# A change to a kernel

A Trainium2 kernel in raw Bass. Each change is traced through the code before it is run; then its result is given, and at the end why.

## The inputs

The reference program's inputs, by name, type and shape:

~~~text
L0_attn_a_X: float32 [8, 256, 128]
L0_attn_a_Wq: float32 [128, 256]
L0_attn_a_Wk: float32 [128, 256]
L0_attn_a_Wv: float32 [128, 256]
L0_attn_a_Wo: float32 [256, 128]
L0_attn_a_lambda_q1: float32 [16, 8]
L0_attn_a_lambda_k1: float32 [16, 8]
L0_attn_a_lambda_q2: float32 [16, 8]
L0_attn_a_lambda_k2: float32 [16, 8]
L0_attn_a_rms_scale: float32 [16]
L0_attn_b_Wq: float32 [128, 128]
L0_attn_b_Wk: float32 [128, 128]
L0_attn_b_Wv: float32 [128, 128]
L0_attn_b_Wo: float32 [128, 128]
L0_ffn_fc1_A: float32 [32, 128, 64]
L0_ffn_fc1_B: float32 [32, 64, 512]
L0_ffn_fc2_A: float32 [32, 512, 64]
L0_ffn_fc2_B: float32 [32, 64, 128]
L0_ffn_fc1_logits: float32 [32]
L0_ffn_fc2_logits: float32 [32]
~~~

## The kernel

This version passes the check below. Parts that the changes do not touch are left out, as marked.

~~~python
from contextlib import ExitStack
import numpy as np
import concourse.bass as bass
from concourse import mybir
F32 = mybir.dt.float32
BF16 = mybir.dt.bfloat16
I32 = mybir.dt.int32
ALU = mybir.AluOpType
ACT = mybir.ActivationFunctionType
AX = mybir.AxisListType.X
P = 128
SEQS, SEQ, D = 8, 256, 128
TILES = SEQS * SEQ // P
FIRST = 1
# ... lines 15 to 20 stand in the diff
PRIMS, R = 32, 64
KR = PRIMS * R // P
LN_EPS = 1e-5
RMS_EPS = 1e-5
LIN_EPS = 1e-12
LAMBDA_INIT = 0.8
SCALE = float(1.0 / np.sqrt(DH))
# ... lines 28 to 34 left out
TILE_ROWS = 64
SROWS = TERMS * DH
XROWS = SROWS + SHIFT_ROWS
GMAPS = 16
HMAPS = GMAPS // 2
GROUPS = SEQS * MAPS // GMAPS
UMAPS = 4
UNITS = SEQS * MAPS // UMAPS
UPG = GMAPS // UMAPS
UPS = MAPS // UMAPS
SLOTS = 16
BANKS_U = 3
PROBS = 4
L_SHIFT, L_EXP, L_PV, L_OT = 4, 6, 8, 9
L_DEN, L_DIFF, L_SQ, L_MS, L_ROOT, L_NORM, L_OPT, L_OPROJ, L_STAT = 16, 17, 19, 19, 20, 21, 22, 23, 23
def live(index, count):
    return not isinstance(index, int) or 0 <= index < count
def past(value):
    return not isinstance(value, int) or value > 0
def hybrid_kernel(nc, X, Wq, Wk, Wv, Wo, lq1, lk1, lq2, lk2, rms_scale, bWq, bWk, bWv, bWo,
# ... lines 55 to 57 left out
    parts_dram = nc.dram_tensor("qk_parts", (SEQS, 2, COMPS + 1, P, SEQ), BF16, kind="Internal").ap()
    with ExitStack() as ctx:
        def sb(name, shape, dt=F32):
            return ctx.enter_context(nc.sbuf_tensor(name, shape, dt))
        def sem(name):
            return ctx.enter_context(nc.semaphore(name))
        ps = ctx.enter_context(nc.psum_tensor("ps", [P, 8, 512], F32))
        xs = sb("xs", [P, TILES, D])
# ... lines 66 to 71 left out
        eps = sb("eps", [P, 1])
# ... lines 73 to 79 left out
        wqkv = sb("wqkv", [P, 3, 2 * D])
        wqk = sb("wqk", [P, 2, 2, P])
        wo_raw = sb("wo_raw", [P, 2, D])
        wo = sb("wo", [P, 2, D])
        rms_col = sb("rms_col", [P, 1])
        wb_raw = sb("wb_raw", [P, 4, D])
        wbT = sb("wbT", [P, 4, D])
# ... lines 87 to 99 left out
        w2 = sb("w2", [P, FCH, D])
        values = sb("values", [P, TILES, HEADS, DV + 1])
        xn1 = sb("xn1", [P, 2, TPS, D])
        xnT1 = sb("xnT1", [P, 2, SEQ])
        qk_parts = sb("qk_parts_sb", [P, 2, 2, COMPS, SEQ], BF16)
# ... lines 105 to 107 left out
        stacks = sb("stacks", [P, 4, 2, HMAPS, SEQ], BF16)
        arena = sb("arena", [P, 20992])
        def carve(at, shape, dt=F32, parts=P):
            n = int(np.prod(shape))
            words = n if dt == F32 else n // 2
            ap = arena[0:parts, at:at + words]
            if dt != F32:
                ap = ap.bitcast(dt)
            names = "abcdef"[:len(shape)]
            if len(shape) > 1:
                ap = ap.rearrange(f"p ({' '.join(names)}) -> p {' '.join(names)}",
                                  **{k: s for k, s in zip(names[1:], shape[1:])})
            return ap, at + words
        a1, at = carve(0, (PRIMS * R,))
        b1, at = carve(at, (KR, F))
        a2, at = carve(at, (FCH, PRIMS, R))
# ... lines 124 to 129 stand in the diff
        rden, at = carve(at, (TPS, MAPS))
        rden2, at = carve(at, (TPS, HEADS))
        o1, at = carve(at, (TPS, HEADS, DV))
        o2, at = carve(at, (TPS, HEADS, DV))
        o_n, at = carve(at, (TPS, HEADS, DV))
        msum, at = carve(at, (TPS * HEADS,))
        mrms, at = carve(at, (TPS * HEADS,))
        oT, at = carve(at, (TPS, 2, P))
# ... lines 138 to 146 left out
        def load_table(act, function):
            column = next(junk_columns)
            nc.scalar.activation(junk[:, column:column + 1], eps[:], function)
# ... lines 150 to 194 left out
        def load_stack(eng, g, slot):
            half = slot % 2
            seq = g // 2
            row = GMAPS * SEQ
            whole = parts_dram[seq, half]
            for w, (q_at, k_at) in enumerate(WINDOWS):
                for h in range(2):
                    src = bass.AP(whole.tensor, whole.offset + q_at * P * SEQ + h * HMAPS * SEQ,
                                  [[row, 2 * DH], [(k_at - q_at) * P * SEQ, 2], [1, HMAPS * SEQ]])
                    first = TILE_ROWS * h + 2 * DH * w
                    eng.dma_start(stacks[first:first + 2 * DH, slot].rearrange("p s m t -> p s (m t)"), src)\
# ... lines 206 to 208 left out
        def token_moments(dve, tick, tile, n, stats_sem, aggr_sem, k, first=0, at=0):
            if past(k):
                dve.wait_ge(aggr_sem, first + 2 * k)
# ... lines 212 to 220 left out
            dve.wait_ge(aggr_sem, first + 2 * k + 1)
            nc.vector.tensor_scalar(moments[:, bass.ds(tile, n), :], moments_new[:, at:at + n, :], 1.0, None,
                                    op0=ALU.mult).then_inc(aggr_sem, 1)
# ... lines 224 to 238 left out
        def scale_factors_scalar(act, slot):
            for i in FACTORS[slot][0]:
                if scaled_by_scalar(i):
# ... lines 242 to 244 left out
                    nc.scalar.activation(a2T[:, (i - 4) % 4, :], ps[:, FT_BANK + i % 2, :], ACT.Copy,
                                         scale=mix_col[:, 1, i - 4:i - 3]).then_inc(fT_done_act, 1)
        def scale_factors_vector(dve, slot):
            for i in FACTORS[slot][0]:
                if i < 4:
                    dve.wait_ge(fT_ps, i + 1)
                    nc.vector.tensor_tensor(
# ... lines 252 to 254 left out
                        op=ALU.mult).then_inc(fT_done, 1)
                elif not scaled_by_scalar(i):
# ... lines 257 to 259 left out
                    nc.vector.tensor_scalar(a2T[:, (i - 4) % 4, :], ps[:, FT_BANK + i % 2, :],
                                            mix_col[:, 1, i - 4:i - 3], None,
                                            op0=ALU.mult).then_inc(fT_done, 1)
        def factors_tensor(pe, slot):
            def factor_transposes(i):
# ... lines 265 to 270 left out
                for j in range(4):
                    if i < 4:
                        c = 4 * i + j
                        src = a1[:, c * P:(c + 1) * P]
                    else:
                        src = a2[:, j, 2 * (i - 4):2 * (i - 3)].rearrange("p k r -> p (k r)")
# ... lines 277 to 354 left out
        def project_gpsimd(pool):
            nc.gpsimd.memset(eps[:], LN_EPS).then_inc(eps_done, 1)
# ... lines 357 to 375 left out
            for b in range(SEQS):
                for side in range(2):
                    pool.wait_ge(mid_done, 2 * b + side + 1)
                    nc.gpsimd.tensor_tensor(part_of(b % 2, side, 2), halves(qk_rest[:, b % 2, side, :]),
                                            part_of(b % 2, side, 1), op=ALU.subtract).then_inc(low_done, 1)
        def project_scalar(act):
            act.wait_ge(eps_done, 1)
            load_log_exp(act)
            for i in range(4):
# ... lines 385 to 392 left out
                nc.scalar.activation(log_var[:, c], moments[:, c, 1], ACT.Ln, bias=eps[:, 0:1]).then_inc(log_done, 1)
                act.wait_ge(log_done, i + 1)
                nc.scalar.activation(rstd[:, c], log_var[:, c], ACT.Exp, scale=-0.5).then_inc(rstd_done, 1)
            def columns(b):
                act.wait_ge(xT_done, b + 1)
                nc.scalar.copy(xnT1[:, b % 2, :], ps[:, X_BANK, 0:SEQ]).then_inc(xnT_done, 1)
            columns(0)
            for b in range(SEQS):
# ... lines 401 to 404 left out
                for side in range(2):
                    act.wait_ge(proj_done, 3 * b + side + 1)
                    nc.scalar.copy(part_of(b % 2, side, 0), halves(proj_bank(b, side))).then_inc(high_done, 1)
# ... lines 408 to 413 left out
                if b == 0:
                    for i in range(2):
                        act.wait_ge(s_lg, 2)
                        nc.scalar.activation(lg_exp[:, i, :], logits[:, i, :], ACT.Exp,
                                             bias=lg_negmax[:, i:i + 1],
# ... lines 419 to 426 left out
            nc.scalar.copy(wbT[:].rearrange("p a b -> p (a b)"), ps[:, X_BANK, :]).then_inc(wbT_done, 1)
        def project_vector(dve):
# ... lines 429 to 435 left out
            def rows(b):
# ... lines 437 to 445 left out
            def split(b):
                for side in range(2):
# ... lines 448 to 450 left out
                    nc.vector.tensor_tensor(
                        halves(qk_rest[:, b % 2, side, :]), halves(proj_bank(b, side)),
                        part_of(b % 2, side, 0), op=ALU.subtract).then_inc(rest_done, 1)
# ... lines 454 to 464 left out
            for i in range(2):
                nc.vector.tensor_reduce(out=lg_negmax[:, i:i + 1], in_=logits[:, i, :], axis=AX, op=ALU.max,
                                        negate=True).then_inc(s_lg, 1)
            def mixing_weights():
# ... lines 469 to 471 left out
                for i in range(2):
                    nc.vector.tensor_scalar(mix[:, i, :], lg_exp[:, i, :], lg_inv[:, i:i + 1], None,
                                            op0=ALU.mult).then_inc(s_mix, 1)
# ... lines 475 to 479 left out
            def lambdas():
                dve.wait_ge(small_in, 16 * 9)
                for i in range(2):
                    nc.vector.tensor_tensor(lam_prod[:, i, :], lam_in[:, 2 * i, :], lam_in[:, 2 * i + 1, :],
                                            op=ALU.mult).then_inc(lam_mul, 1)
                for i in range(2):
                    dve.wait_ge(lam_mul, i + 1)
                    nc.vector.tensor_reduce(out=lam_sum[:, i, :],
                                            in_=lam_prod[:, i, :].rearrange("p (h d) -> p h d", d=DH),
                                            axis=AX, op=ALU.add).then_inc(s_lam, 1)
            def output_weights():
                dve.wait_ge(s_lame, 1)
                nc.vector.scalar_tensor_tensor(out=lam[:], in0=lam_exp[:, 0, :], scalar=LAMBDA_INIT,
                                               in1=lam_exp[:, 1, :], op0=ALU.add, op1=ALU.subtract)\
                    .then_inc(s_lam, 1)
                dve.wait_ge(rms_in, 16 * P // DV)
                nc.vector.tensor_scalar(wo[:], wo_raw[:], rms_col[:, 0:1], 1.0 - LAMBDA_INIT,
                                        op0=ALU.mult, op1=ALU.mult).then_inc(wo_done, 1)
            for b in range(SEQS):
                split(b)
                if b + 2 < SEQS:
                    rows(b + 2)
# ... lines 502 to 512 left out
        def project_tensor(pe):
# ... lines 514 to 528 left out
            for b in range(SEQS):
# ... lines 530 to 532 left out
                for side in range(2):
                    bank_free(b, side)
                    for c in range(2):
                        last = nc.tensor.matmul(proj_bank(b, side)[:, c * SEQ:(c + 1) * SEQ],
# ... lines 537 to 549 left out
            last.then_inc(wbT_ps, 1)
            pe.wait_ge(wbT_done, 1)
            pe.wait_ge(rest_done, 2 * SEQS)
            pe.wait_ge(v_done, SEQS)
        cleared = sem("cleared")
        shift_in = [[sem(f"shift_in{i}{h}") for h in range(2)] for i in range(4)]
# ... lines 556 to 561 stand in the diff
        exp_done = sem("exp_done")
        masked = sem("masked")
        pv_done = sem("pv_done")
        ot_copied = sem("ot_copied")
        ott_done = sem("ott_done")
        o_copied = sem("o_copied")
        rden_done = sem("rden_done")
        post = sem("post")
        sq_done = sem("sq_done")
        ms_raw = sem("ms_raw")
        ms_log = sem("ms_log")
        normed = sem("normed")
        nT_done = sem("nT_done")
        oT_done = sem("oT_done")
        oproj_done = sem("oproj_done")
        resid_done = sem("resid_done")
# ... lines 578 to 584 stand in the diff
            for it in range(UNITS // SLOTS):
                for j in range(SLOTS):
                    emit(it, j)
                    if it == 0 and j <= HEAD_SLOTS:
                        head(j)
            for j in range(L_STAT - UPS + 1):
                amid(j)
                emit(UNITS // SLOTS, j)
        def unit(it, j, lag):
            return SLOTS * it + j - lag
        def group(it, j, lag):
# ... lines 596 to 605 stand in the diff
                sp.wait_ge(shift_lo, g + 1)
                for h in range(2):
                    for part in range(SHIFT_ROWS):
                        row = TILE_ROWS * h + SROWS + part
                        sp.dma_start(stacks[row:row + 1, slot, 0],
                                     shift[HMAPS * h:HMAPS * (h + 1), slot % 2, part, :])\
                          .then_inc(shift_in[slot][h], 16)
            store_shift(0, 0)
            load_stack(sp, 3, 3)
            for it in range(GROUPS // 4 - 1):
                for k in range(4):
                    g = 4 * it + k
                    store_shift(g + 1, (k + 1) % 4)
                    sp.wait_ge(scoredT, BANKS_U * UPG * (g + 1))
                    load_stack(sp, g + 4, k)
            for g in range(GROUPS - 4, GROUPS - 1):
                store_shift(g + 1, (g + 1) % 4)
        def attend_gpsimd(pool, amid):
            def normalise(it, j):
                b = seq(it, j, L_NORM)
                if (j - L_NORM) % UPS == 0 and live(b, SEQS):
                    pool.wait_ge(root, FIRST + b + 1)
                    nc.gpsimd.tensor_tensor(
# ... lines 629 to 634 stand in the diff
                n = unit(it, j, L_EXP)
                if live(n, UNITS):
                    r = (j - L_EXP) % PROBS
                    for s in range(BANKS_U):
                        pool.wait_ge(exp_done, BANKS_U * n + s + 1)
                        carry_wait(pool, tick_pool)
                        if s < 2:
                            diag = probs[:, r, s, :].rearrange("p (m q) -> p m q", m=2)[:, :, 0:P]
                        else:
                            diag = probs[:, r, s, :].rearrange("p (m q) -> p m q", m=UMAPS)
# ... lines 645 to 653 stand in the diff
                    v = (j - L_DEN) // UPS % 2
                    num = o_sb[:, v].rearrange("p t (h c) d -> p (t h) c d", c=2)
                    inv = rden.rearrange("p t (h c) -> p (t h) c", c=2)
                    pool.wait_ge(rden_done, b + 1)
                    if past(b):
                        pool.wait_ge(post, FIRST + 4 * b)
                        pool.wait_ge(normed, FIRST + b)
                    nc.gpsimd.tensor_tensor(rden2, rden.rearrange("p t (h c) -> p t h c", c=2)[:, :, :, 1],
                                            lam[:].unsqueeze(1).to_broadcast([P, TPS, HEADS]),
                                            op=ALU.mult).then_inc(post, 1)
                    nc.gpsimd.tensor_tensor(o1.rearrange("p t h d -> p (t h) d"), num[:, :, 0, 0:DV],
                                            inv[:, :, 0:1].to_broadcast([P, TPS * HEADS, DV]),
                                            op=ALU.mult).then_inc(post, 1)
                b = seq(it, j, L_DIFF)
                if (j - L_DIFF) % UPS == 0 and live(b, SEQS):
                    v = (j - L_DIFF) // UPS % 2
                    num = o_sb[:, v].rearrange("p t (h c) d -> p (t h) c d", c=2)
                    pool.wait_ge(post, FIRST + 4 * b + 1)
                    nc.gpsimd.tensor_tensor(
                        o2.rearrange("p t h d -> p (t h) d"), num[:, :, 1, 0:DV],
                        rden2.rearrange("p t h -> p (t h)").unsqueeze(2).to_broadcast([P, TPS * HEADS, DV]),
# ... lines 675 to 686 stand in the diff
                n = unit(it, j, L_EXP)
                g = group(it, j, L_SHIFT)
                if live(n, UNITS):
                    r = (j - L_EXP) % PROBS
                    if past(n - PROBS + 1):
# ... lines 692 to 708 stand in the diff
                    act.wait_ge(pv_done, n + 1)
# ... lines 710 to 731 stand in the diff
                    nc.scalar.activation(mrms, msum, ACT.Exp, scale=-0.5).then_inc(root, 1)
            def columns(it, j):
# ... lines 734 to 749 stand in the diff
                if slot == HEAD_SLOTS - 1:
                    act.wait_ge(acc_done, FGROUPS)
                    nc.scalar.copy(w2[:].rearrange("p a b -> p (a b)"), ps[:, ACC_BANK, :]).then_inc(w12_done, 1)
            turns(act, emit, amid, head)
# ... lines 754 to 773 stand in the diff
                if (j - L_MS) % UPS == 0 and live(b, SEQS):
                    dve.wait_ge(sq_done, b + 1)
                    if past(b):
                        dve.wait_ge(root, FIRST + b)
                    nc.vector.tensor_reduce(out=msum, in_=o_n.rearrange("p t h d -> p (t h) d"), axis=AX,
                                            op=ALU.add).then_inc(ms_raw, 1)
            def emit(it, j):
                n = unit(it, j, 0)
                if live(n, UNITS):
                    uu, gs = j % UPG, j // UPG % 2
# ... lines 784 to 805 stand in the diff
                if (j - L_DEN) % UPS == 0 and live(b, SEQS):
                    v = (j - L_DEN) // UPS % 2
                    dve.wait_ge(o_copied, UPS * (b + 1))
                    if past(b):
                        dve.wait_ge(post, FIRST + 4 * b)
                    nc.vector.reciprocal(rden, o_sb[:, v, :, :, DV]).then_inc(rden_done, 1)
                b = seq(it, j, L_STAT)
                if (j - L_STAT) % UPS == 0 and live(b, SEQS):
                    dve.wait_ge(resid_done, FIRST + b + 1)
                    token_moments(dve, tick_dve, TPS * b, TPS, st2_done, mom2_done, b, FIRST)
            def head(slot):
                if slot < HEAD_SLOTS:
                    scale_factors_vector(dve, SEQS + slot)
                if slot == HEAD_SLOTS:
                    scaled_wait(dve, FGROUPS - 1)
                    nc.vector.memset(ps[:, O_BANK:O_BANK + 2, 0:SEQ], 0.0).then_inc(cleared, 1)
            turns(dve, emit, amid, head)
        def attend_tensor(pe, amid):
            pe.sem_inc(nT_done, FIRST)
            def scores_wait(it, j, s):
                n = unit(it, j, 0)
                slot = j // UPG % 4
# ... lines 828 to 841 stand in the diff
                    if m == UMAPS - 1:
                        last.then_inc(scored, 1)
                else:
                    nc.tensor.matmul(bank[:, m * SEQ:(m + 1) * SEQ], q[:, m0 + 2 * s - 2 + m, P:SEQ],
                                     k[:, m0 + 2 * s - 2 + m, :], start=(m == 0), stop=False,
                                     skip_group_check=True)
# ... lines 848 to 854 stand in the diff
            def shifted_wait(it, j, s):
                n = unit(it, j, L_EXP)
                jj = j - L_EXP
# ... lines 858 to 865 stand in the diff
                jj = j - L_EXP
                if not live(unit(it, j, L_EXP), UNITS):
# ... lines 868 to 874 stand in the diff
                    if m == 1:
                        last.then_inc(scoredT, 1)
                else:
                    last = nc.tensor.matmul(bank[:, m * P:(m + 1) * P], k[:, m0 + m, P:SEQ],
                                            q[:, m0 + m, P:SEQ], start=True, stop=True)
                    if m == UMAPS - 1:
# ... lines 881 to 895 left out
            def weigh_values(it, j, t):
                n = unit(it, j, L_PV)
                jj = j - L_PV
                p, r, tile = jj % PROBS, jj % 2, TPS * seq(it, j, L_PV) + t
                if t == 0:
                    if not past(n):
# ... lines 902 to 911 stand in the diff
                        nc.tensor.matmul(ps[32 * m:32 * m + DV + 1, O_BANK + r, 0:SEQ], values[:, tile, head, :],
                                         probs[:, p, m // 2, m % 2 * SEQ:m % 2 * SEQ + SEQ],
                                         start=True, stop=False, skip_group_check=True)
                    else:
                        last = nc.tensor.matmul(ps[32 * m:32 * m + DV + 1, O_BANK + r, P:SEQ],
                                                values[:, tile, head, :], probs[:, p, 2, m * P:(m + 1) * P],
# ... lines 918 to 920 left out
            def emit(it, j):
                both(it, j, 0)
                if live(unit(it, j, L_PV), UNITS):
                    for t in range(TPS):
                        weigh_values(it, j, t)
                g = group(it, j, L_SHIFT)
                if (j - L_SHIFT) % UPG == 0 and live(g, GROUPS):
# ... lines 928 to 938 stand in the diff
                both(it, j, 1)
                both(it, j, 2)
# ... lines 941 to 984 stand in the diff
                if slot < HEAD_SLOTS:
                    factors_tensor(pe, SEQS + slot)
            turns(pe, emit, amid, head)
        BT = 4
        BLOCKS = TILES // BT
        SPB = BT // TPS
        at = 0
        hT, at = carve(at, (2, FCH, BT * P))
        f_xn, at = carve(at, (2, BT, D))
        f_xnT, at = carve(at, (2, BT * P))
# ... lines 995 to 998 left out
        def block_log(act, S, *blocks):
            for k in blocks:
                c = slice(BT * k, BT * k + BT)
                nc.scalar.activation(log_var[:, c], moments[:, c, 1], ACT.Ln, bias=eps[:, 0:1]).then_inc(S["log"], 1)
        def block_rstd(act, S, *blocks):
            for k in blocks:
                c = slice(BT * k, BT * k + BT)
                act.wait_ge(S["log"], k + 1)
                nc.scalar.activation(rstd[:, c], log_var[:, c], ACT.Exp, scale=-0.5).then_inc(S["rstd"], 1)
        def block_shift(dve, S, *blocks):
            for k in blocks:
                c = slice(BT * k, BT * k + BT)
                dve.wait_ge(S["rstd"], k + 1)
                nc.vector.scalar_tensor_tensor(out=shift_ln[:, c], in0=moments[:, c, 0], scalar=-1.0,
                                               in1=rstd[:, c], op0=ALU.mult, op1=ALU.mult).then_inc(S["ln"], 1)
        def normed_rows(act, out_tile, tile):
            return nc.scalar.activation(out_tile, xs[:, tile, :], ACT.Identity, bias=shift_ln[:, bass.ds(tile, 1)],
                                        scale=rstd[:, bass.ds(tile, 1)])
# ... lines 1017 to 1023 left out
        def feed_columns_scalar(act, S, k):
# ... lines 1025 to 1027 left out
            nc.scalar.copy(f_xnT[:, k % 2, :], ps[:, k % 2, :]).then_inc(S["xnT"], 1)
# ... lines 1029 to 1035 left out
        def feed_residual_vector(dve, S, k):
            x4 = xs[:, BT * k:BT * k + BT, :].rearrange("p t d -> p (t d)")
            dve.wait_ge(S["down"], k + 1)
            nc.vector.tensor_tensor(x4, ps[:, 6 + k % 2, :], x4, op=ALU.add).then_inc(S["res"], 1)
# ... lines 1040 to 1056 left out
        def feed_down_tensor(pe, S, k):
# ... lines 1058 to 1060 left out
            for t in range(BT):
                for c in range(FCH):
                    last = nc.tensor.matmul(ps[:, 6 + k % 2, t * D:(t + 1) * D],
# ... lines 1064 to 1073 left out
        EG = 3
        at = feed_end
        xn, at = carve(at, (2, TPS, D))
        xnT, at = carve(at, (2, TPS * P))
        low, at = carve(at, (2, TPS, 2 * D))
        phi, at = carve(at, (2, TPS, 2 * D))
        vb, at = carve(at, (2, TPS, D))
        kv, at = carve(at, (2, TPS, E1, D))
        prod, at = carve(at, (2, E1, D))
        nd, at = carve(at, (2, TPS, E1, HEADS))
        inv, at = carve(at, (2, TPS, HEADS))
        o, at = carve(at, (2, TPS, D))
        oT_l, at = carve(at, (2, TPS * P))
# ... lines 1087 to 1100 left out
        def linear_gpsimd(pool, amid):
            pool.sem_inc(L["oraw"], FIRST)
            def emit(it, u):
                b, w = 2 * it + u - BACK, (u - BACK) % 2
                if live(b, SEQS):
                    pool.wait_ge(L["inv"], b + 1)
                    if past(b - 1):
                        pool.wait_ge(L["oT"], FIRST + b - 1)
# ... lines 1109 to 1113 left out
                    pool.wait_ge(L["oraw"], FIRST + b + 1)
# ... lines 1115 to 1134 left out
        def linear_scalar(act, amid):
            def emit(it, u):
# ... lines 1137 to 1145 left out
                if live(b, SEQS):
                    for t in range(TPS):
# ... lines 1148 to 1150 left out
                        nc.scalar.activation(low[:, w, t, :], ps[:, 1 + t, 0:2 * D], ACT.Relu,
                                             scale=-1.0).then_inc(L["neg"], 1)
                        if past(b - 1):
                            act.wait_ge(L["kv"], 2 * TPS * (b - 1))
                        nc.scalar.copy(vb[:, w, t, :], ps[:, 1 + t, 2 * D:3 * D]).then_inc(L["v"], 1)
# ... lines 1156 to 1159 left out
                if live(b, SEQS):
# ... lines 1161 to 1163 left out
                    nc.scalar.copy(xnT[:, u, :], ps[:, 0, 0:TPS * P]).then_inc(L["xnT"], 1)
                b, w = 2 * it + u - BACK, (u - BACK) % 2
                if live(b, SEQS):
                    act.wait_ge(L["oT"], FIRST + b + 1)
                    if past(b - 1):
                        act.wait_ge(L["out"], FIRST + b - 1)
                    nc.scalar.copy(oT_l[:, w, :], ps[:, 7, 0:TPS * P]).then_inc(L["oTs"], 1)
            slots(act, emit, amid)
        def linear_vector(dve, amid):
            def weigh(it, u, i):
                b, w = 2 * it + u - SUM, (u - SUM) % 2
                if live(b, SEQS):
# ... lines 1176 to 1179 left out
                    nc.vector.tensor_tensor(
# ... lines 1181 to 1183 left out
                        op=ALU.mult).then_inc(L["prod"], 1)
            def sum_width(it, u, t):
                b, w = 2 * it + u - SUM, (u - SUM) % 2
                if live(b, SEQS):
                    dve.wait_ge(L["prod"], 2 * EG * b + EG * (t + 1))
                    if past(b - 1):
                        dve.wait_ge(L["oraw"], FIRST + b - 1)
                    nc.vector.tensor_reduce(
                        out=nd[:, w, t].rearrange("p e h -> p (e h)"),
                        in_=prod[:, t].rearrange("p e (h d) -> p (e h) d", d=DH), axis=AX,
                        op=ALU.add).then_inc(L["nd"], 1)
            def elu(it, u, t):
                b, w = 2 * it + u - PROJ, (u - PROJ) % 2
                if live(b, SEQS):
# ... lines 1198 to 1201 left out
                    nc.vector.scalar_tensor_tensor(
                        out=phi[:, w, t, :], in0=ps[:, 1 + t, 0:2 * D], scalar=0.0,
                        in1=low[:, w, t, :], op0=ALU.max, op1=ALU.add).then_inc(L["phi"], 1)
            def emit(it, u):
# ... lines 1206 to 1219 left out
                if live(b, SEQS):
                    dve.wait_ge(L["out"], FIRST + b + 1)
                    x2 = xs[:, bass.ds(2 * b, 2), :].rearrange("p t d -> p (t d)")
# ... lines 1223 to 1227 left out
        def linear_tensor(pe, amid):
            pe.sem_inc(L["out"], FIRST)
            pe.sem_inc(L["oT"], FIRST)
            def running_sums(it, u, i):
                b, w = 2 * it + u - SUM, (u - SUM) % 2
                if live(b, SEQS):
# ... lines 1234 to 1237 left out
                    bank = ps[:, 3 + (2 * EG * w + i) % 4, 0:EG * D]
                    rows = kv[:, w, t, EG * e:EG * e + EG, :].rearrange("p e d -> p (e d)")
                    last = nc.tensor.matmul(bank, upto[:], rows, start=True, stop=(t == 0))
                    if t == 1:
                        rows = kv[:, w, 0, EG * e:EG * e + EG, :].rearrange("p e d -> p (e d)")
                        last = nc.tensor.matmul(bank, ones[:], rows, start=False, stop=True)
                    last.then_inc(L["pre"], 1)
            def emit(it, u):
# ... lines 1246 to 1267 left out
                if live(b, SEQS):
# ... lines 1269 to 1273 left out
                    last.then_inc(L["oT"], 1)
# ... lines 1275 to 1284 left out
        with nc.Block() as block:
# ... lines 1286 to 1296 left out
            def _(act):
                def amid_attend(slot):
                    if slot == TAIL - 3:
                        act.wait_ge(mom2_done, FIRST + 2 * SPB * 3)
# ... lines 1301 to 1320 left out
                def amid_linear(slot):
                    if slot == 0:
                        act.wait_ge(mom2_done, FIRST + 2 * SEQS)
# ... lines 1324 to 1372 left out
            @block.vector
            def _(dve):
                def amid_attend(slot):
                    if slot == TAIL - 2:
                        dve.wait_ge(scoredT, BANKS_U * UNITS)
# ... lines 1378 to 1403 left out
            @block.tensor
            def _(pe):
                def amid_attend(slot):
                    if slot == TAIL - 1:
                        pe.wait_ge(maxed, BANKS_U * UNITS)
                        feed_transpose_tensor(pe, F1, 0)
# ... lines 1410 to 1416 stand in the diff
                        pe.wait_ge(o_copied, UNITS)
                        feed_down_tensor(pe, F1, 0)
                        feed_up_tensor(pe, F1, 2)
                def amid_linear(slot):
                    if slot == 0:
                        pe.wait_ge(resid_done, FIRST + SEQS)
# ... lines 1423 to 1461 left out
_OUTS = [((SEQS, SEQ, D), 'float32')]
def kernel(**inputs):
# ... lines 1464 to 1469 left out
    for name in _INS:
        a = _np.ascontiguousarray(inputs[name])
        arrays[f"in_{name}_dram"] = a
        args.append(nc.dram_tensor(f"in_{name}_dram", a.shape, _mybir.dt.from_np(a.dtype), kind="ExternalInput").ap())
    for i, (shape, dtype) in enumerate(_OUTS):
        dt = _mybir.dt.from_np(_np.dtype(dtype))
        args.append(nc.dram_tensor(f"out_{i}_dram", shape, dt, kind="ExternalOutput").ap())
# ... lines 1477 to 1479 left out
~~~

## The check

Each version is built for the chip and then run in the instruction-level simulator with its race detector on. The run must end, and the outputs must be finite and agree with the reference within bounds. A version can fail by a data race, a semaphore race, a deadlock, NaN or inf, wrong values, a read of memory that it has not written, or a refusal by the build. The simulator fills memory that was never written with NaN and refuses most reads of bytes that still belong to an earlier tile.

## Change 1, to the kernel above

~~~diff
--- before.py
+++ after.py
@@ -15,6 +15,7 @@
 TPS = SEQ // P
 HEADS, DH = 16, 8
 DV = 2 * DH
+ROOT_OF_INV_DV = 0.25
 MAPS = 2 * HEADS
 F = 512
 FCH = F // P
@@ -124,6 +125,7 @@
         b2, at = carve(at, (KR, D))
         rowmax, at = carve(0, (2, TPS, GMAPS))
         shift, at = carve(at, (2, SHIFT_ROWS, SEQ), BF16, GMAPS)
+        negated, at = carve(at, (SEQ,), F32, GMAPS)
         probs, at = carve(at, (PROBS, BANKS_U, 512))
         ot_sb, at = carve(at, (2, SEQ))
         o_sb, at = carve(at, (2, TPS, MAPS, DV + 1))
@@ -556,6 +558,7 @@
         scored = sem("scored")
         maxed = sem("maxed")
         maxT_done = sem("maxT_done")
+        negated_done = sem("negated_done")
         shift_hi = sem("shift_hi")
         shift_lo = sem("shift_lo")
         scoredT = sem("scoredT")
@@ -578,7 +581,13 @@
         st2_done = sem("st2_done")
         mom2_done = sem("mom2_done")
         root = sem("root")
-        S_BANK, T_BANK, O_BANK, M_BANK = 0, 3, 5, 7
+        T_BANKS, O_BANK = (5, 4), 6
+        def s_bank(n, s):
+            first = 3 * n % 4
+            return (first, min((first + 1) % 4, (first + 2) % 4), max((first + 1) % 4, (first + 2) % 4))[s]
+        def wide_banks(n):
+            one, two = s_bank(n, 1), s_bank(n, 2)
+            return ps[:, one:two + 1:two - one, :]
         TAIL = UPS + 1
         TAIL_OUT = L_OPT - UPS
         def turns(eng, emit, amid, head):
@@ -596,10 +605,42 @@
             return (SLOTS // UPG) * it + (j - lag) // UPG
         def seq(it, j, lag):
             return (SLOTS // UPS) * it + (j - lag) // UPS
-        def maxima_home(it, j):
-            if not past(group(it, j, L_SHIFT)):
-                return ps[0:GMAPS, M_BANK, 0:SEQ]
-            return ps[0:GMAPS, O_BANK + 1, SEQ:2 * SEQ]
+        SCORE, MAXIMA, PROJECTED, ROWS = "score", "maxima", "projected", "rows"
+        def turn_order(slot):
+            n, g, b = slot - L_EXP, slot - L_SHIFT, slot - L_OPROJ
+            order = [(SCORE, n, 0)] if live(n, UNITS) else []
+            if g % UPG == 0 and 0 < g < UNITS:
+                order.append((MAXIMA, g // UPG))
+            if b % UPS == 0 and 0 <= b // UPS < SEQS - 1:
+                order.append((PROJECTED, b // UPS))
+            order += [(SCORE, n, 1), (SCORE, n, 2)] if live(n, UNITS) else []
+            b = slot - L_OPT
+            if b % UPS == 0 and 0 <= b // UPS < SEQS - 1:
+                order.append((ROWS, b // UPS))
+            return order
+        turn_list = [t for slot in range(UNITS + L_STAT) for t in turn_order(slot)]
+        turn = {t: k for k, t in enumerate(turn_list)}
+        def turn_bank(*t):
+            return T_BANKS[turn[t] % 2]
+        def turn_free(pe, *t):
+            k = turn[t] - 2
+            if k < 0:
+                return
+            kind, at, *rest = turn_list[k]
+            if kind == SCORE:
+                pe.wait_ge(exp_done, BANKS_U * at + rest[0] + 1)
+            elif kind == MAXIMA:
+                pe.wait_ge(negated_done, at + 1)
+            elif kind == PROJECTED:
+                pe.wait_ge(resid_done, FIRST + at + 1)
+            else:
+                pe.wait_ge(oT_done, at + 1)
+        def maxima_home(g):
+            return ps[0:GMAPS, turn_bank(MAXIMA, g) if g > 0 else O_BANK + 1, SEQ:2 * SEQ]
+        def rows_bank(b):
+            return turn_bank(ROWS, b) if b < SEQS - 1 else O_BANK + 1
+        def projected_bank(b):
+            return turn_bank(PROJECTED, b) if b < SEQS - 1 else O_BANK + 1
         def attend_sync(sp):
             load_stack(sp, 2, 2)
             def store_shift(g, slot):
@@ -629,6 +670,18 @@
                         o_n.rearrange("p t h d -> p (t h) d"), o1.rearrange("p t h d -> p (t h) d"),
                         mrms.unsqueeze(2).to_broadcast([P, TPS * HEADS, DV]),
                         op=ALU.mult).then_inc(normed, 1)
+            def shift_parts(it, j):
+                g = group(it, j, L_SHIFT)
+                if (j - L_SHIFT) % UPG == 0 and live(g, GROUPS):
+                    k = g % 2
+                    pool.wait_ge(negated_done, g + 1)
+                    if past(g - 1):
+                        for h in range(2):
+                            pool.wait_ge(shift_in[(g - 2) % 4][h], 32 * ((g - 2) // 4 + 1))
+                    nc.gpsimd.tensor_copy(shift[:, k, 0, :], negated).then_inc(shift_hi, 1)
+                    pool.wait_ge(shift_hi, g + 1)
+                    nc.gpsimd.tensor_tensor(shift[:, k, 1, :], negated, shift[:, k, 0, :], op=ALU.subtract)\
+                        .then_inc(shift_lo, 1)
             for started in (post, normed):
                 pool.sem_inc(started, FIRST)
             def emit(it, j):
@@ -645,9 +698,12 @@
                         nc.gpsimd.affine_select(out=diag, in_=diag, compare_op=ALU.is_ge, fill=0.0, base=0,
                                                 pattern=[[0, 2 if s < 2 else UMAPS], [1, P]],
                                                 channel_multiplier=-1).then_inc(masked, 1)
+                        if s == 0:
+                            shift_parts(it, j)
                         if s == 1:
                             normalise(it, j)
                 else:
+                    shift_parts(it, j)
                     normalise(it, j)
                 b = seq(it, j, L_DEN)
                 if (j - L_DEN) % UPS == 0 and live(b, SEQS):
@@ -675,12 +731,6 @@
                         op=ALU.mult).then_inc(post, 1)
                     pool.wait_ge(post, FIRST + 4 * b + 3)
                     nc.gpsimd.tensor_tensor(o1, o1, o2, op=ALU.subtract).then_inc(post, 1)
-                b = seq(it, j, L_SQ)
-                if (j - L_SQ) % UPS == 0 and live(b, SEQS):
-                    pool.wait_ge(post, FIRST + 4 * b + 4)
-                    if past(b):
-                        pool.wait_ge(nT_done, FIRST + b)
-                    nc.gpsimd.tensor_tensor(o_n, o1, o1, op=ALU.mult).then_inc(sq_done, 1)
             turns(pool, emit, amid, lambda slot: None)
         def attend_scalar(act, amid):
             def emit(it, j):
@@ -692,17 +742,29 @@
                         act.wait_ge(pv_done, n - PROBS + 1)
                     for s in range(BANKS_U):
                         act.wait_ge(scoredT, BANKS_U * n + s + 1)
-                        bank = T_BANK + (j - L_EXP + s) % 2
+                        bank = turn_bank(SCORE, n, s)
                         nc.scalar.activation(probs[:, r, s, :], ps[:, bank, :], ACT.Exp,
                                              scale=SCALE).then_inc(exp_done, 1)
                         if s == 0 and (j - L_SHIFT) % UPG == 0 and live(g, GROUPS):
-                            shift_high(it, j)
+                            negate(g)
                         if s == 0:
+                            squares(it, j)
                             inverse_root(it, j)
                 if not live(n, UNITS) and (j - L_SHIFT) % UPG == 0 and live(g, GROUPS):
-                    shift_high(it, j)
+                    negate(g)
                 if not live(n, UNITS):
+                    squares(it, j)
                     inverse_root(it, j)
+                n = unit(it, j, L_OT)
+                if live(n, UNITS):
+                    u, v = (j - L_OT) % UPS, (j - L_OT) // UPS % 2
+                    act.wait_ge(ott_done, n + 1)
+                    b = seq(it, j, L_OT)
+                    if u == 0 and past(b - 1):
+                        act.wait_ge(post, FIRST + 4 * (b - 1))
+                    src = ps[:, O_BANK + (j - L_OT) % 2, SEQ:2 * SEQ].rearrange("p (t m d) -> p t m d", t=TPS, m=UMAPS)
+                    nc.scalar.copy(o_sb[:, v, :, UMAPS * u:UMAPS * u + UMAPS, :],
+                                   src[:, :, :, 0:DV + 1]).then_inc(o_copied, 1)
                 n = unit(it, j, L_PV)
                 if live(n, UNITS):
                     r = (j - L_PV) % 2
@@ -710,22 +772,21 @@
                     if past(n - 1):
                         act.wait_ge(ott_done, n - 1)
                     nc.scalar.copy(ot_sb[:, r, :], ps[:, O_BANK + r, 0:SEQ]).then_inc(ot_copied, 1)
-                n = unit(it, j, L_OT)
-                if live(n, UNITS):
-                    u, v = (j - L_OT) % UPS, (j - L_OT) // UPS % 2
-                    act.wait_ge(ott_done, n + 1)
-                    b = seq(it, j, L_OT)
-                    if u == 0 and past(b - 1):
-                        act.wait_ge(post, FIRST + 4 * (b - 1))
-                    src = ps[:, M_BANK, 0:TPS * P].rearrange("p (t m d) -> p t m d", t=TPS, m=UMAPS)
-                    nc.scalar.copy(o_sb[:, v, :, UMAPS * u:UMAPS * u + UMAPS, :],
-                                   src[:, :, :, 0:DV + 1]).then_inc(o_copied, 1)
                 columns(it, j)
+            def squares(it, j):
+                b = seq(it, j, L_SQ)
+                if (j - L_SQ) % UPS == 0 and live(b, SEQS):
+                    act.wait_ge(post, FIRST + 4 * b + 4)
+                    if past(b):
+                        act.wait_ge(nT_done, FIRST + b)
+                    nc.scalar.activation(o_n.rearrange("p t h d -> p (t h d)"),
+                                         o1.rearrange("p t h d -> p (t h d)"), ACT.Square,
+                                         scale=ROOT_OF_INV_DV).then_inc(sq_done, 1)
             def inverse_root(it, j):
                 b = seq(it, j, L_ROOT)
                 if (j - L_ROOT) % UPS == 0 and live(b, SEQS):
                     act.wait_ge(ms_raw, FIRST + b + 1)
-                    nc.scalar.activation(msum, msum, ACT.Ln, scale=1.0 / DV, bias=eps[:, 0:1]).then_inc(ms_log, 1)
+                    nc.scalar.activation(msum, msum, ACT.Ln, bias=eps[:, 0:1]).then_inc(ms_log, 1)
                     act.wait_ge(ms_log, b + 1)
                     if past(b):
                         act.wait_ge(normed, FIRST + b)
@@ -734,16 +795,13 @@
                 b = seq(it, j, L_OPT)
                 if (j - L_OPT) % UPS == 0 and live(b, SEQS):
                     act.wait_ge(nT_done, FIRST + b + 1)
-                    nc.scalar.copy(oT.rearrange("p a b c -> p (a b c)"), ps[:, M_BANK, :])\
+                    nc.scalar.copy(oT.rearrange("p a b c -> p (a b c)"), ps[:, rows_bank(b), :])\
                         .then_inc(oT_done, 1)
-            def shift_high(it, j):
-                g, k = group(it, j, L_SHIFT), (j - L_SHIFT) // UPG
+            def negate(g):
                 act.wait_ge(maxT_done, g + 1)
-                if past(g - 1):
-                    for h in range(2):
-                        act.wait_ge(shift_in[(k - 2) % 4][h], 32 * (it + (k - 2) // 4 + 1))
-                nc.scalar.activation(shift[:, k % 2, 0, :], maxima_home(it, j), ACT.Copy,
-                                     scale=-1.0).then_inc(shift_hi, 1)
+                if past(g):
+                    act.wait_ge(shift_lo, g)
+                nc.scalar.activation(negated, maxima_home(g), ACT.Copy, scale=-1.0).then_inc(negated_done, 1)
             def head(slot):
                 if slot < HEAD_SLOTS:
                     scale_factors_scalar(act, SEQS + slot)
@@ -754,20 +812,12 @@
         def attend_vector(dve, amid):
             for started in (ms_raw, resid_done, mom2_done, root):
                 dve.sem_inc(started, FIRST)
-            def shift_low(it, j):
-                g = group(it, j, L_SHIFT)
-                if (j - L_SHIFT) % UPG == 0 and live(g, GROUPS):
-                    k = (j - L_SHIFT) // UPG
-                    dve.wait_ge(shift_hi, g + 1)
-                    nc.vector.scalar_tensor_tensor(
-                        out=shift[:, k % 2, 1, :], in0=maxima_home(it, j), scalar=-1.0,
-                        in1=shift[:, k % 2, 0, :], op0=ALU.mult, op1=ALU.subtract).then_inc(shift_lo, 1)
             def residual(it, j):
                 b = seq(it, j, L_OPROJ)
                 if (j - L_OPROJ) % UPS == 0 and live(b, SEQS):
                     dve.wait_ge(oproj_done, b + 1)
                     x2 = xs[:, bass.ds(2 * b, 2), :].rearrange("p t d -> p (t d)")
-                    nc.vector.tensor_tensor(x2, ps[:, M_BANK, 0:TPS * D], x2, op=ALU.add)\
+                    nc.vector.tensor_tensor(x2, ps[:, projected_bank(b), 0:TPS * D], x2, op=ALU.add)\
                         .then_inc(resid_done, 1)
             def mean_squares(it, j):
                 b = seq(it, j, L_MS)
@@ -784,22 +834,20 @@
                     dve.wait_ge(scored, BANKS_U * n + 1)
                     carry_wait(dve, tick_dve)
                     for m in range(UMAPS):
-                        block = ps[:, S_BANK, m * P:(m + 1) * P]
+                        block = ps[:, s_bank(n, 0), m * P:(m + 1) * P]
                         at = UMAPS * uu + m
                         last = nc.vector.tensor_tensor_reduce(
                             out=block, in0=block, in1=future[:], scale=1.0, scalar=LOWEST, op0=ALU.add,
                             op1=ALU.max, accum_out=rowmax[:, gs, 0, at:at + 1])
                     last.then_inc(maxed, 1)
-                    shift_low(it, j)
                     residual(it, j)
                     dve.wait_ge(scored, BANKS_U * (n + 1))
                     nc.vector.tensor_reduce(
-                        out=rowmax[:, gs, 1, UMAPS * uu:UMAPS * (uu + 1)],
-                        in_=ps[:, S_BANK + 1:S_BANK + 3, :].rearrange("p b (m k) -> p (b m) k", m=2),
+                        out=rowmax[:, gs, 1, UMAPS * uu:UMAPS * (uu + 1)].rearrange("p (b m) -> p b m", b=2),
+                        in_=wide_banks(n).rearrange("p b (m k) -> p b m k", m=2),
                         axis=AX, op=ALU.max).then_inc(maxed, 2)
                     mean_squares(it, j)
                 else:
-                    shift_low(it, j)
                     residual(it, j)
                     mean_squares(it, j)
                 b = seq(it, j, L_DEN)
@@ -828,14 +876,16 @@
                 if live(n, UNITS):
                     if s == 0 and j % UPG == 0:
                         pe.wait_ge(stack_in[slot], 16 * 2 * len(WINDOWS) * (it + 1))
-                    if past(n):
-                        pe.wait_ge(maxed, BANKS_U * (n - 1) + s + 1)
+                    if past(n) and s == 1:
+                        pe.wait_ge(maxed, BANKS_U * (n - 1) + 1)
+                    if past(n) and s == 2:
+                        pe.wait_ge(maxed, BANKS_U * n)
             def scores(it, j, s, m):
                 if not live(unit(it, j, 0), UNITS):
                     return
                 half, m0 = j % UPG // 2, UMAPS * (j % 2)
                 q, k = (stack_rows(j // UPG % 4, side, half, SROWS) for side in range(2))
-                bank = ps[:, S_BANK + s, :]
+                bank = ps[:, s_bank(unit(it, j, 0), s), :]
                 if s == 0:
                     last = nc.tensor.matmul(bank[:, m * P:(m + 1) * P], q[:, m0 + m, 0:P],
                                             k[:, m0 + m, 0:P], start=True, stop=True)
@@ -848,7 +898,7 @@
             def score_masks(it, j):
                 if live(unit(it, j, 0), UNITS):
                     for s in range(1, BANKS_U):
-                        bank = ps[:, S_BANK + s, :]
+                        bank = ps[:, s_bank(unit(it, j, 0), s), :]
                         nc.tensor.matmul(bank.rearrange("p (m k) -> p m k", m=2)[:, :, P:SEQ], ident_bf[:],
                                          future_bf[:], start=False, stop=True,
                                          skip_group_check=True).then_inc(scored, 1)
@@ -858,8 +908,7 @@
                 if live(n, UNITS):
                     if s == 0 and jj % 2 == 0:
                         pe.wait_ge(shift_in[jj // UPG % 4][jj % UPG // 2], 32 * (it + jj // SLOTS + 1))
-                    if past(BANKS_U * n + s - 1):
-                        pe.wait_ge(exp_done, BANKS_U * n + s - 1)
+                    turn_free(pe, SCORE, n, s)
                     if n == 0 and s == 1:
                         pe.wait_ge(w12_done, 2)
             def shifted(it, j, s, m):
@@ -868,7 +917,7 @@
                     return
                 half, m0 = jj % UPG // 2, UMAPS * (jj % 2)
                 q, k = (stack_rows(jj // UPG % 4, side, half, XROWS) for side in range(2))
-                bank = ps[:, T_BANK + (jj + s) % 2, :]
+                bank = ps[:, turn_bank(SCORE, unit(it, j, L_EXP), s), :]
                 if s < 2:
                     last = nc.tensor.matmul(bank[:, m * SEQ:(m + 1) * SEQ], k[:, m0 + 2 * s + m, 0:P],
                                             q[:, m0 + 2 * s + m, :], start=True, stop=True)
@@ -902,10 +951,7 @@
                         pe.wait_ge(cleared, 1)
                     pe.wait_ge(masked, BANKS_U * (n + 1))
                     if past(n - 1):
-                        pe.wait_ge(ot_copied, n - 1)
-                    g = group(it, j, L_SHIFT)
-                    if (j - L_SHIFT) % UPG == 1 and live(g, GROUPS):
-                        pe.wait_ge(shift_lo, g + 1)
+                        pe.wait_ge(o_copied, n - 1)
                 for m in range(UMAPS):
                     head = 2 * (jj % UPS) + m // 2
                     if t == 0:
@@ -928,11 +974,9 @@
                     k = (j - L_SHIFT) // UPG
                     pe.wait_ge(maxed, BANKS_U * UPG * (g + 1))
                     if past(g):
-                        pe.wait_ge(shift_lo, g)
-                    if past(unit(it, j, L_PV)):
-                        pe.wait_ge(ot_copied, unit(it, j, L_PV))
+                        turn_free(pe, MAXIMA, g)
                     for t in range(TPS):
-                        last = nc.tensor.transpose(maxima_home(it, j)[:, t * P:(t + 1) * P],
+                        last = nc.tensor.transpose(maxima_home(g)[:, t * P:(t + 1) * P],
                                                    rowmax[:, k % 2, t, :], ident[:])
                     last.then_inc(maxT_done, 1)
                 output_projection(it, j)
@@ -941,44 +985,33 @@
                 score_masks(it, j)
                 n = unit(it, j, L_OT)
                 if live(n, UNITS):
-                    b = seq(it, j, L_OPT + 1)
-                    if (j - L_OPT - 1) % UPS == 0 and live(b, SEQS):
-                        pe.wait_ge(oT_done, b + 1)
-                    b = seq(it, j, L_OPROJ)
-                    if (j - L_OPROJ) % UPS == 0 and live(b, SEQS):
-                        pe.wait_ge(resid_done, FIRST + b + 1)
                     pe.wait_ge(ot_copied, n + 1)
-                    if past(n):
-                        pe.wait_ge(o_copied, n)
                     for t in range(TPS):
-                        last = nc.tensor.transpose(ps[:, M_BANK, t * P:(t + 1) * P],
+                        last = nc.tensor.transpose(ps[:, O_BANK + (j - L_OT) % 2, SEQ + t * P:SEQ + (t + 1) * P],
                                                    ot_sb[:, (j - L_OT) % 2, t * P:(t + 1) * P], ident[:])
                     last.then_inc(ott_done, 1)
                 b = seq(it, j, L_OPT)
                 if (j - L_OPT) % UPS == 0 and live(b, SEQS):
                     pe.wait_ge(normed, FIRST + b + 1)
-                    transposes_copied(it, j + 1)
-                    if past(b):
-                        pe.wait_ge(resid_done, FIRST + b)
+                    if b < SEQS - 1:
+                        turn_free(pe, ROWS, b)
+                    else:
+                        pe.wait_ge(o_copied, UNITS)
                     flat = o_n.rearrange("p t h d -> p t (h d)")
                     for t in range(TPS):
                         for c in range(2):
-                            last = nc.tensor.transpose(ps[:, M_BANK, (2 * t + c) * P:(2 * t + c + 1) * P],
+                            last = nc.tensor.transpose(ps[:, rows_bank(b), (2 * t + c) * P:(2 * t + c + 1) * P],
                                                        flat[:, t, c * P:(c + 1) * P], ident[:])
                     last.then_inc(nT_done, 1)
-            def transposes_copied(it, j):
-                n = unit(it, j, L_OT)
-                n = min(n, UNITS) if isinstance(n, int) else n
-                if past(n):
-                    pe.wait_ge(o_copied, n)
             def output_projection(it, j):
                 b = seq(it, j, L_OPROJ)
                 if (j - L_OPROJ) % UPS == 0 and live(b, SEQS):
                     pe.wait_ge(oT_done, b + 1)
-                    transposes_copied(it, j)
+                    if b < SEQS - 1:
+                        turn_free(pe, PROJECTED, b)
                     for t in range(TPS):
                         for c in range(2):
-                            last = nc.tensor.matmul(ps[:, M_BANK, t * D:(t + 1) * D], oT[:, t, c, :],
+                            last = nc.tensor.matmul(ps[:, projected_bank(b), t * D:(t + 1) * D], oT[:, t, c, :],
                                                     wo[:, c, :], start=(c == 0), stop=(c == 1))
                     last.then_inc(oproj_done, 1)
             def head(slot):
@@ -1410,7 +1443,8 @@
                         feed_transpose_tensor(pe, F1, 1)
                     if slot == TAIL:
                         pe.wait_ge(exp_done, BANKS_U * UNITS)
-                        pe.wait_ge(ot_copied, UNITS)
+                        pe.wait_ge(oT_done, SEQS - 1)
+                        pe.wait_ge(resid_done, FIRST + SEQS - 1)
                         feed_up_tensor(pe, F1, 0)
                         feed_up_tensor(pe, F1, 1)
                         feed_transpose_tensor(pe, F1, 2)
~~~

### Trace

1. Hunks in order.
   - `ROOT_OF_INV_DV = 0.25` is a new constant.
   - `negated`, a [16, 256] F32 carve, adds 256 words to `arena`.
   - `negated_done` is a new semaphore.
   - `S_BANK`/`T_BANK`/`M_BANK` go. Scores rotate over banks 0–3 (`s_bank`, `wide_banks`), `T_BANKS` is (5, 4), and `O_BANK` is 6 (so 6 and 7).
   - `turn_order`, `turn_bank`, `turn_free` and the home functions share banks 4/5 among shifted scores, maxima, rows and projections.
   - Pool gains `shift_parts` and loses the squares.
   - Scalar gains `negate` and `squares`, and its `L_OT` copy moves before the `L_PV` copy, reading the upper half of an O bank.
   - Vector loses `shift_low`; its maxima read `s_bank` and `wide_banks`.
   - Tensor changes `scores_wait`, `shifted_wait`, the wait in `weigh_values`, and where the transposes and projections land.
   - The tail waits on `oT_done` and `resid_done`.

2. Squares. `ACT.Square` with scale 0.25 gives o1²/16. DV is 16, so the dropped `scale=1.0 / DV` in the Ln is accounted for. `squares` waits `post >= FIRST + 4 * b + 4`, the count after the Pool subtraction, and `nT_done` before overwriting `o_n`. The value agrees.

3. Negated maxima. `negate(g)` waits `maxT_done >= g+1`, and for g > 0 `shift_lo >= g`, so Pool has finished with `negated` for g-1. Pool waits `negated_done >= g+1`, then `shift_in[(g-2)%4]` at `32*((g-2)//4+1)`, before rewriting the slot. Its second instruction waits `shift_hi >= g+1`. GpSimd reads only SBUF here, which suits the Trainium skill's PSUM page: GpSimd cannot touch PSUM.

4. Does the turn list match issue order on the tensor queue? In `emit` the order is `both(0)`, weigh, maxima, projection, `both(1)`, `both(2)`, then rows. `turn_order` lists SCORE 0, MAXIMA, PROJECTED, SCORE 1, SCORE 2, ROWS. At slot 8, n = 2: SCORE(2,0), MAXIMA 1, SCORE(2,1), SCORE(2,2). SCORE(2,2) waits `negated_done >= 2`. Scalar issues that after exp of (2,0), which needs only SCORE(2,0). No cycle appears among these lines.

5. O banks. Unit n's values land in bank 6 + n%2, columns 0–255, and its transposes in columns 256–511 after `ot_copied >= n+1`. Unit n+2 reuses the bank and waits `o_copied >= n+1`, which covers unit n. Both readers have then left the bank. Scalar's wait on `ott_done >= n+1` in the `L_OT` copy depends on `ot_copied` from the slot before (`L_PV` 8, `L_OT` 9), so moving that copy ahead does not close a loop.

6. Score banks by hand, from `first = 3 * n % 4` and the min/max of the next two.
   - n=0: s=0 in 0, s=1 in 1, s=2 in 2.
   - n=1: 3; 0; 1.
   - n=2: 2; min(3, 0) = 0; 3.
   - n=3: 1; 2; 3.
   - n=4: as n=0.

   The first bank of n is the one that n-1 does not use, so s=0 needs only n-2 finished. At n-1, s=2 waited `maxed >= 3*(n-1)`, exactly all of n-2, and the same queue issues n later. The missing s=0 wait is covered.

7. The s=1 wait is `pe.wait_ge(maxed, BANKS_U * (n - 1) + 1)`. `maxed` gains 1 after the vector engine has processed the s=0 bank and 2 after the wide reduction, three per unit. So 3(n-1)+1 says that only the first bank of n-1 is free. Is `s_bank(n, 1)` always that bank?
   - n=1: bank 0, first of n=0 is bank 0; matches.
   - n=2: bank 0, first of n=1 is bank 3; no match.
   - n=3: bank 2, first of n=2 is bank 2; matches.
   - n=4: bank 1, first of n=3 is bank 1; matches.
   - n=62 (n%4 = 2, if UNITS is 8*32/4 = 64): bank 0, first of n=61 is bank 3; no match.

   The sorting by `min`/`max`, which gives `wide_banks` a positive stride, swaps the two banks whenever n % 4 == 2.

8. At n=2 the matmuls of s=1 write bank 0 once `maxed >= 4`. Bank 0 then holds s=1 of unit 1. Its reader is the vector `tensor_reduce` with `in_=wide_banks(n)`, for n=1 banks 0 and 1, issued after `scored >= 6`; its completion alone takes `maxed` from 4 to 6. The write needs 4, so nothing in this pair orders it after the read. The old wait, 3(n-1)+s+1 = 5 for s=1, could only be met by the +2, and so covered it.

9. Does another wait order them? Around n=2 the `head` code has waits in omitted lines that could involve the vector engine, so a later trip is tested: n=10, j=10. The tensor queue issues s=0 scores, shifted s=0 of unit 4, then values of unit 2. The waits are `shift_in` for group 1, `exp_done`, `masked >= 9` and `o_copied >= 1`. Group 1's shift depends on `maxed >= 24`, units 0–7 only. MAXIMA comes at j=8 and 12, not 10. `exp_done` and `masked` concern units at most 4. The s=1 wait needs `maxed >= 28`, while unit 9's wide reduction raises it to 30. For n=10 the banks are 2; 0; 3 and for n=9 they are 3; 0; 1. Bank 0 is read and written unordered. The s=2 wait, `maxed >= 30`, comes only after s=1 has been issued.

10. Could an unseen line close it? Lines 881 to 895 are omitted, and the printed `scores_wait` is complete. No printed wait between the reduction and the write names a later `maxed` count. The Trainium skill's PSUM page says a TensorE write and a VectorE access to one bank and quadrant at once collide, and a `start=True` write also replaces the values to be reduced.

11. Remaining places. `cleared` zeroes columns 0–255 of banks 6 and 7 by the vector engine, while group 0's maxima use bank 7 columns 256–511; `HEAD_SLOTS` is not printed, so that order stays undecided. The tail now waits `oT_done >= 7` and `resid_done`, which releases banks 4 and 5.

12. Weighing. Turn order, O banks and squares close. The s=1 score write at n % 4 == 2 has no order against the preceding unit's wide reduction on bank 0, on every loop trip. This is an ordering fault rather than a stuck wait, and a race detector is expected to report it ahead of any wrong maximum. The forecast is a data race in PSUM.

Verdict before the run: it fails with a data race (chance of passing: 6 in 100).

### Result

The version failed with a data race.

~~~text
PsumBankConflict: PSUM bank conflict (core 0): PE WRITE(ps) and the earlier PE WRITE(ps) both use PSUM bank 0, partitions 0-31, and nothing orders them: the earlier instruction is PE instruction #204 and engine PE is only synchronized with PE instructions through #202. PSUM collision: two Tensor Engine matmuls from different row tiles (stationary operands at SBUF partitions 0 and 64, tiling mode 64x128) write the same PSUM bank quadrant (partitions 0-127 and 0-127) without ordering. The PE array runs different row tiles of one tiling mode concurrently; on trn2 this is NRT error 1004 (PSUM_COLLISION) at 4 or more fp32 columns per matmul and silently wrong sums at 1-2 columns.
Prior Instruction I-4280 :  PE Matmult out=[dt.float32@ps_set+256:[[4096, 128], [1, 256]]] in=[dt.bfloat16@stacks_set+3328:[[16384, 48], [1, 256]], dt.bfloat16@stacks_set+1408:[[16384, 48], [1, 128]]] start_tensor_calc=False stop_tensor_calc=False tile_size=(64, 128) tile_position=(0, 0) 
Current Instruction I-4302 :  PE Matmult wait:S[maxed]>=4 out=[dt.float32@ps_set:[[4096, 128], [1, 256]]] in=[dt.bfloat16@stacks_set+1050624:[[16384, 48], [1, 256]], dt.bfloat16@stacks_set+1048704:[[16384, 48], [1, 128]]] start_tensor_calc=True stop_tensor_calc=False tile_size=(64, 128) tile_position=(64, 0) 
~~~

## Trying a fix

Steps 7 and 8 found this: I-4302 is unit 2's s=1 write with `maxed>=4`, I-4280 unit 1's s=1 write, both in bank 0, from row tiles 64 and 0. The repair must require `maxed>=6` wherever `s_bank(n, 1)` is not unit n-1's first bank.

~~~diff
--- before.py
+++ after.py
@@ -878,5 +878,6 @@
                         pe.wait_ge(stack_in[slot], 16 * 2 * len(WINDOWS) * (it + 1))
                     if past(n) and s == 1:
-                        pe.wait_ge(maxed, BANKS_U * (n - 1) + 1)
+                        first_freed = s_bank(n, 1) == s_bank(n - 1, 0)
+                        pe.wait_ge(maxed, BANKS_U * (n - 1) + 1 if first_freed else BANKS_U * n)
                     if past(n) and s == 2:
                         pe.wait_ge(maxed, BANKS_U * n)
~~~

At n % 4 == 2 the s=1 write now waits for the preceding wide reduction, which itself follows both score masks, so reader and earlier writer are ordered. That reduction needs only matmuls issued earlier, so no cycle is expected. The other three residues keep a matching count. The remaining risk is bank 7, where the `cleared` memset and group 0's maxima meet with `HEAD_SLOTS` unprinted, and left-out factor banks against scores in bank 3. Chance of passing: 66 in 100.

The patched version passed the check.

The patched version passed the check; it was not run on a chip. The patch cures the fault. It gives up the early s=1 start at n % 4 == 2. "must require `maxed>=6` wherever" is wrong as a general count: 6 is right for unit 2 and too low for later units such as n=10, where 30 is needed, and the patch asks for `BANKS_U * n`. Giving s=1 the freed bank in `s_bank` would keep the early start, with `wide_banks` mended to match. The forecast's doubts about banks 7 and 3 guessed at left-out lines.

## Why change 1 failed

The rule that decides the case comes from the message and the Trainium skill's PSUM page: matmuls of different row tiles of one tiling mode that write one bank and quadrant need synchronisation, which queue order does not give. Before the change s=1 always used bank 1, and its count could only be met after the wide reduction, which waits for both score masks. That ordered the reader and the earlier writer alike. After the change the count 3(n-1)+1 frees only `s_bank(n - 1, 0)`, while at n % 4 == 2 the s=1 write enters `s_bank(n - 1, 1)`.

A chip could be harmed too: the PSUM page gives collisions for row tiles and for a VectorE access that coincides with the write, and the write can replace unreduced scores.

The trace in hindsight. The forecast was right. Step 7 decided it by comparing `s_bank(n, 1)` with the bank that the count frees, and step 8 put numbers on it (4 against 6). Step 10 cites a TensorE write against a VectorE access, and step 12 expects a data race with the wide reduction as the partner; the check named two PE writes first, left unordered by the same wait. Step 9 moved to n=10 because of omitted `head` lines; the message shows the fault already at unit 2. Step 11's doubt about `cleared` rests on the unprinted `HEAD_SLOTS`; the patched version keeps those lines and passed the check, though no run tested them alone.

To carry over. When banks rotate and one semaphore count frees only some of them, list the banks for a full period and check that each early write enters a bank that its count, or a wait already passed on its queue, has freed. If matmuls come from different row tiles, check the write against earlier PE writes as well as against the reader.
